# A change to a kernel

A Trainium2 kernel in raw Bass. Each change is traced through the code before it is run; then its result is given, and at the end why.

## The inputs

From the reference program:

~~~python
kernel_name = 'mk_seq_preln_d2_jaxref_r8_88d67a'
~~~

The reference program's inputs, by name, type and shape:

~~~text
L0_attn_x: float32 [16, 256, 128]
L0_attn_Wqkv: float32 [1536, 128]
L0_attn_Wo: float32 [128, 512]
L0_ffn_W1: float32 [8, 128, 512]
L0_ffn_b1: float32 [8, 512]
L0_ffn_W2: float32 [8, 512, 128]
L0_ffn_b2: float32 [8, 128]
L0_ffn_Wr: float32 [128, 8]
L0_ffn_br: float32 [8]
L1_attn_w_attn: float32 [128, 384]
L1_attn_w_proj: float32 [128, 128]
L1_ffn_Wg: float32 [128, 8]
L1_ffn_W1: float32 [8, 128, 256]
L1_ffn_W2: float32 [8, 256, 128]
~~~

## The kernel

This version passes the check below. Parts that the changes do not touch are left out, as marked.

~~~python
import numpy as np
import concourse.bass as bass
from concourse import mybir
from contextlib import ExitStack
P = 128
B, T, D = 16, 256, 128
NTOK = B * T
NT = NTOK // P
# ... lines 9 to 15 stand in the diff
C0, C1 = F0 // P, F1 // P
H1, DH1 = 16, 8
KV = H1 * DH1 * DH1
CAP = NTOK // E
LN_EPS = 1e-5
LA_EPS = 1e-6
MAXT = NT + E - 1
ROW = D + 4
MEAN, RSTD, GATE, ID = D, D + 1, D + 2, D + 3
W0R = F0 + C0 * D + C0 + D
W1R = F1 + C1 * D
# ... lines 27 to 33 stand in the diff
    sorted0 = nc.dram_tensor("sorted0", (MAXT * P, ROW), fp32, kind="Internal").ap()
    sorted1 = nc.dram_tensor("sorted1", (MAXT * P, ROW), fp32, kind="Internal").ap()
    x_mid = nc.dram_tensor("x_mid", (NTOK, D), fp32, kind="Internal").ap()
    x_mid_tiles = x_mid.rearrange("(t p) d -> p t d", p=P)
    ctx = ExitStack()
    with ctx:
        def sb(name, shape, dt=fp32):
            return ctx.enter_context(nc.sbuf_tensor(name, shape, dt))
        def sem(name):
# ... lines 43 to 51 stand in the diff
        wr_sb = sb("wr_sb", [P, E])
        br_sb = sb("br_sb", [P, E])
        wattn_sb = sb("wattn_sb", [P, 3 * D])
        wproj_sb = sb("wproj_sb", [P, D])
# ... lines 56 to 58 left out
        pad = sb("pad", [P, ROW])
        bits_sb = sb("bits_sb", [P, NBITS], i32)
        n_tok = sb("n_tok", [P, 2, TB, D])
        nT = sb("nT", [P, 2, T])
# ... lines 63 to 74 stand in the diff
        mv = sb("mv", [P, NT, 2])
        ve = sb("ve", [P, NT])
        sd = sb("sd", [P, NT])
        rt = sb("rt", [P, NT])
# ... lines 79 to 97 left out
        base = sb("base", [P, E])
# ... lines 99 to 119 left out
        ph = sb("ph", [P, 4, 2 * D])
        lv = sb("lv", [P, 2, D])
        kv = arena[:, 0:4 * KV].rearrange("p (n c) -> p n c", n=4)
# ... lines 123 to 129 stand in the diff
        bank = [ctx.enter_context(nc.psum_tensor(f"bank{i}", [P, 512], fp32)) for i in range(8)]
        loaded_c = sem("loaded_c")
        loaded_x = sem("loaded_x")
        loaded_a = sem("loaded_a")
        loaded_w = sem("loaded_w")
        padded = sem("padded")
        const_done = sem("const_done")
        pool_const = sem("pool_const")
# ... lines 138 to 140 left out
        pool_passed, dve_passed = sem("pool_passed"), sem("dve_passed")
        yb_ready, l_red, l_eps, l_rec = sem("yb_ready"), sem("l_red"), sem("l_eps"), sem("l_rec")
        block = ctx.enter_context(nc.Block())
        def wait(eng, s, value):
            if isinstance(value, int) and value <= 0:
                return
            eng.wait_ge(s, value)
        def wait_apart(eng, s, value, passed):
            eng.wait_ge(s, value)
            eng.sem_inc(passed, 1)
        def steady(eng, head, tail, total, body, unroll=2):
            last = head + (total - head - tail) // unroll * unroll
            for k in range(head):
                body(k, k % unroll, k // unroll)
            with eng.Fori(head // unroll, last // unroll) as i:
                for j in range(unroll):
                    body(i * unroll + j, j, i)
            for k in range(last, total):
                body(k, k % unroll, k // unroll)
        def within(k, lo, hi):
            return not isinstance(k, int) or lo <= k < hi
        def bc(ap, shape):
            return ap.to_broadcast(shape)
        ident_f, ident_b = cf[:, IDENT:IDENT + P], cb[:, IDENT:IDENT + P]
        upto_f, ones_f = cf[:, UPTO:UPTO + P], cf[:, ONES:ONES + P]
        before_b, ones_b, mask_b = cb[:, BEFORE:BEFORE + P], cb[:, ONES:ONES + P], cb[:, MASK:MASK + P]
        names = dict(
# ... lines 168 to 183 stand in the diff
                      "rank_ps", "slot_ready", "scattered", "ge_ready", "cnt_ps",
                      "row_in", "row_used", "w_copied", "fn_ready", "ft_ps", "ft_sb", "h_ps", "h_sb", "y_ps",
                      "y_out", "y_sent"):
# ... lines 187 to 193 left out
        l = {n: sem("l_" + n) for n in ("x", "n", "t_ps", "t_sb", "qkv", "exp", "relu", "v", "phi", "kv", "cum",
                                        "mul", "y", "yt_ps", "yt_sb", "pr", "res")}
        @block.sync
        def _(sp):
            sp.dma_start(cf[:, :], consts).then_inc(loaded_c, 16)
# ... lines 199 to 206 stand in the diff
                with sp.Fori(0, MAXT) as t:
                    sp.dma_start(dst[bass.ts(t, P), :], pad[:, :]).then_inc(padded, 16)
            for dst, src in ((wr_sb, wr), (br_sb, br), (w0_sb, w0), (wattn_sb, wattn), (wproj_sb, wproj),
                             (wg_sb, wg), (w1_sb, w1), (bits_sb, bits)):
                sp.dma_start(dst[:], src).then_inc(loaded_w, 16)
            for r, src in ((0, sorted0), (1, sorted1)):
                sp.wait_ge(rs("scattered", r), 16 * NT)
                def load_rows(k, k4, turn):
                    wait(sp, y_sent[r][k4], 16 * turn)
                    sp.dma_start(xr[:, k4, :], src[bass.ts(k, P), :]).then_inc(row_in[r][k4], 16)
                steady(sp, 4, 1, MAXT, load_rows, 4)
                if r == 0:
                    for k4 in range(4):
                        sp.wait_ge(y_sent[0][k4], 16 * sent(k4))
                    for c in range(4):
                        sp.dma_start(xt[:, 8 * c:8 * c + 8, 0:D], x_mid_tiles[:, 8 * c:8 * c + 8, :]).then_inc(l["x"], 16)
            for k4 in range(4):
                sp.wait_ge(y_sent[1][k4], 16 * sent(k4))
        @block.gpsimd
# ... lines 226 to 232 stand in the diff
            pool.iota(ewt[:, :], pattern=[[-1, E]], base=E, channel_multiplier=0,
# ... lines 234 to 249 stand in the diff
                for t in range(NT):
                    pool.indirect_dma_start(dst, bass.IndirectOffsetOnAxis(ap=slots[:, t:t + 1].bitcast(u32), axis=0),
                                            xt[:, t, :], None).then_inc(rs("scattered", r), 16)
                target = (x_mid, out)[r]
                def send(k, k4, turn):
                    wait_apart(pool, rs("y_out", r), k + 1, pool_passed)
                    pool.indirect_dma_start(target, bass.IndirectOffsetOnAxis(ap=xr[:, k4, ID:ID + 1].bitcast(u32), axis=0),
                                            yo[:, k4 % 2, :], None, bounds_check=NTOK - 1, oob_is_err=False)\
                        .then_inc(y_sent[r][k4], 16)
                steady(pool, 4, 1, MAXT, send, 4)
# ... lines 260 to 280 stand in the diff
                    wait(pe, S["nt_sb"], b + 1)
                g_wait(b, use)
                pair0, isk = 2 * (use // 2), use % 2
                for j in range(2):
                    col = (isk * NPAIR + pair0 + j) * P
                    mm = pe.matmul(G[use % 2][:, j * T:(j + 1) * T], wqkv_sb[:, col:col + P], nT[:, u, :],
                                   start=True, stop=True)
                mm.then_inc(S["g_full"], 1)
            def project_v(b, u, use):
                g_wait(b, use)
# ... lines 291 to 349 stand in the diff
                if n == 0:
# ... lines 351 to 364 stand in the diff
                    if within(b, 0, B):
                        scores(b, u, h)
                    if h >= 2:
                        if within(b, 0, B):
# ... lines 369 to 383 stand in the diff
            def route_logits(r, w):
                def group(g, u):
                    wait(pe, rs("rn_ready", r), g + 1)
                    wait(pe, rs("rt_sb", r), g - 1)
                    for j in range(4):
                        mm = pe.transpose(bank[u][:, j * P:(j + 1) * P], rn[:, u, j, :], ident_f)
                    mm.then_inc(rs("rt_ps", r), 1)
                def logits(g, u):
                    wait(pe, rs("rt_sb", r), g + 1)
                    for j in range(4):
                        mm = pe.matmul(Lb[:, bass.ds((4 * g + j) * E, E)], rnT[:, u, j * P:(j + 1) * P], w[:, :],
                                       start=True, stop=True)
                    mm.then_inc(rs("lg_done", r), 1)
# ... lines 397 to 406 left out
            def experts(r, F):
                C = F // P
                def rows_across(k, u):
                    wait(pe, rs("fn_ready", r), k + 1)
                    wait(pe, rs("ft_sb", r), k - 1)
                    pe.transpose(bank[u][:, 0:P], fn[:, u, :], ident_f).then_inc(rs("ft_ps", r), 1)
                def up(k, u, k4):
# ... lines 414 to 416 left out
                    for c in range(C):
                        mm = pe.matmul(bank[2 + u][:, c * P:(c + 1) * P], wb[:, k4, c * P:(c + 1) * P], fnT[:, u, :],
                                       start=True, stop=True)
                    mm.then_inc(rs("h_ps", r), 1)
                def down(k, u, k4):
                    wait(pe, rs("h_sb", r), k + 1)
                    wait(pe, rs("y_out", r), k - 1)
                    for c in range(C):
                        mm = pe.matmul(bank[4 + u][:, 0:D], hT[:, u, c * P:(c + 1) * P],
                                       wb[:, k4, F + c * D:F + (c + 1) * D], start=(c == 0), stop=(c == C - 1))
                    mm.then_inc(rs("y_ps", r), 1)
# ... lines 428 to 440 left out
            def l_turn(k, u):
                wait(pe, l["n"], k + 1)
                wait(pe, l["t_sb"], k)
                pe.transpose(bank[7][:, 0:P], ln[:, u, :], ident_f).then_inc(l["t_ps"], 1)
# ... lines 445 to 462 left out
            def l_turn_y(k, u):
                wait(pe, l["y"], k + 1)
                pe.transpose(bank[u][:, P:2 * P], yl[:, u, :], ident_f).then_inc(l["yt_ps"], 1)
            def l_project(k, u):
                wait(pe, l["yt_sb"], k + 1)
                wait(pe, l["res"], k - 1)
                pe.matmul(bank[u][:, 2 * P:3 * P], ylT[:, u, :], wproj_sb[:, :], start=True, stop=True)\
                    .then_inc(l["pr"], 1)
            def linear_attention(i, k4, turn):
                u = k4 % 2
                if within(i, 1, NT + 1):
                    l_qkv(i - 1, 1 - u)
                if within(i, 2, NT + 2):
                    l_cumulate(i - 2, u, (k4 - 2) % 4)
                if within(i, 3, NT + 3):
                    l_turn_y(i - 3, 1 - u)
                    l_project(i - 3, 1 - u)
                if within(i, 0, NT):
                    l_turn(i, u)
            steady(pe, 8, 3, NT + 3, linear_attention, 4)
# ... lines 483 to 490 left out
        def _(act):
            def deviations(n):
                act.wait_ge(var_ready, n)
                act.activation(sd[:, :], ve[:, :], ACT.Sqrt).then_inc(sd_ready, 1)
            deviations(1)
# ... lines 496 to 537 stand in the diff
                    u = g % 2
                    act.wait_ge(rs("rt_ps", r), g + 1)
                    wait(act, rs("lg_done", r), g - 1)
                    act.activation(rnT[:, u, :], bank[u][:, :], ACT.Copy).then_inc(rs("rt_sb", r), 1)
                act.wait_ge(rs("exp_in", r), 1)
                act.activation(rc[:, :, :], rb[:, :, :], ACT.Exp).then_inc(rs("exp_out", r), 1)
            def experts(r, F):
                C = F // P
                act.preload_act_table(ACT.Gelu)
                def hidden(k, k4, turn):
# ... lines 548 to 550 left out
                    if r == 0:
                        for c in range(C):
                            ins = act.activation(hT[:, u, c * P:(c + 1) * P], bank[2 + u][:, c * P:(c + 1) * P], ACT.Gelu,
                                                 bias=wb[:, k4, F + C * D + c:F + C * D + c + 1])
                    else:
                        ins = act.activation(hT[:, u, 0:F], bank[2 + u][:, 0:F], ACT.Gelu)
                    ins.then_inc(rs("h_sb", r), 1)
                steady(act, 4, 1, MAXT, hidden, 4)
# ... lines 559 to 562 left out
            act.preload_act_table(ACT.Exp)
            def linear_attention(i, k4, turn):
                u = k4 % 2
                if within(i, 1, NT + 1):
                    k, v = i - 1, 1 - u
                    qkv = bank[6]
                    wait(act, l["qkv"], k + 1)
                    wait(act, l["phi"], k - 1)
                    act.activation(ex[:, v, :], qkv[:, 0:2 * D], ACT.Exp).then_inc(l["exp"], 1)
                    act.activation(rl[:, v, :], qkv[:, 0:2 * D], ACT.Relu).then_inc(l["relu"], 1)
                    wait(act, l["kv"], k - 1)
                    act.activation(lv[:, v, :], qkv[:, 2 * D:3 * D], ACT.Copy).then_inc(l["v"], 1)
                if within(i, 3, NT + 3):
                    k, v = i - 3, 1 - u
                    wait(act, l["yt_ps"], k + 1)
                    act.activation(ylT[:, v, :], bank[v][:, P:2 * P], ACT.Copy).then_inc(l["yt_sb"], 1)
                if within(i, 0, NT):
                    wait(act, l["t_ps"], i + 1)
                    act.activation(lnT[:, u, :], bank[7][:, 0:P], ACT.Copy).then_inc(l["t_sb"], 1)
            steady(act, 8, 3, NT + 3, linear_attention, 4)
# ... lines 583 to 586 left out
        def _(dve):
            links = [0]
            def link(ins):
                links[0] += 1
                ins.then_inc(chain, 1)
                dve.wait_ge(chain, links[0])
            def normalise_stats():
# ... lines 594 to 600 left out
                dve.tensor_scalar(ve[:, :], mv[:, :, 1], LN_EPS, None, ALU.add).then_inc(var_ready, 1)
            def normalise_rstd(n):
                dve.wait_ge(sd_ready, n)
                link(dve.reciprocal(rt[:, :], sd[:, :]))
                link(dve.tensor_tensor(nrt[:, :], rt[:, :], rt[:, :], ALU.mult))
                link(dve.tensor_tensor(nrt[:, :], nrt[:, :], ve[:, :], ALU.mult))
                link(dve.tensor_scalar(nrt[:, :], nrt[:, :], -0.5, 1.5, ALU.mult, ALU.add))
                link(dve.tensor_tensor(xt[:, :, RSTD], rt[:, :], nrt[:, :], ALU.mult))
            def normalise(dst, row):
# ... lines 610 to 622 stand in the diff
                    ins = normalise(n_tok[:, u, tb, :], xt_row(TB * b + tb))
                ins.then_inc(S["n_ready"], 1)
# ... lines 625 to 702 stand in the diff
            FULL = [P, E, NT]
            def over_e(a):
                return a.rearrange("p e t -> p t e")
            def per_token(a):
                return bc(a[:, None, :], FULL)
            def per_expert(a):
                return bc(a[:, :, None], FULL)
            def logits(r):
                for g in range(NT // 4):
                    u = g % 2
                    wait(dve, rs("rt_ps", r), g - 1)
                    for j in range(4):
                        ins = normalise(rn[:, u, j, :], xt[:, 4 * g + j, :])
                    ins.then_inc(rs("rn_ready", r), 1)
                dve.wait_ge(rs("lg_done", r), NT // 4)
                ps = Lb[:, 0:NT * E].rearrange("p (t e) -> p e t", e=E)
                if r == 0:
                    link(dve.tensor_tensor(lg[:, :, :], ps, per_expert(br_sb[:, :]), ALU.add))
                else:
                    link(dve.tensor_copy(lg[:, :, :], ps))
                link(dve.tensor_reduce(tm[:, :], over_e(lg[:, :, :]), AX.X, ALU.max))
                dve.tensor_tensor(rb[:, :, :], lg[:, :, :], per_token(tm[:, :]), ALU.subtract).then_inc(rs("exp_in", r), 1)
            def first_equal(values):
                link(dve.tensor_tensor(ra[:, :, :], values, per_token(tm[:, :]), ALU.is_equal))
                link(dve.tensor_tensor(ra[:, :, :], ra[:, :, :], per_expert(ewt[:, :]), ALU.mult))
                link(dve.tensor_reduce(tn[:, :], over_e(ra[:, :, :]), AX.X, ALU.max))
# ... lines 729 to 755 left out
            def experts(r, F, width, weights):
                C = F // P
                def prepare(k, u, k4, turn):
# ... lines 759 to 762 left out
                    wait(dve, row_in[r][k4], 16 * (turn + 1))
                    wait(dve, rs("ft_ps", r), k - 1)
                    normalise(fn[:, u, :], xr[:, k4, :]).then_inc(rs("fn_ready", r), 1)
                def evacuate(k, u):
                    wait(dve, rs("ft_ps", r), k + 1)
                    wait(dve, rs("h_ps", r), k - 1)
                    dve.tensor_copy(fnT[:, u, :], bank[u][:, 0:P]).then_inc(rs("ft_sb", r), 1)
                def finish(k, u, k4, turn):
                    wait(dve, rs("y_ps", r), k + 1)
                    wait(dve, y_sent[r][(k4 - 2) % 4], 16 * (turn + 1 if k4 >= 2 else turn))
                    y = bank[4 + u][:, 0:D]
                    if r == 0:
                        b2 = F + C * D + C
                        dve.tensor_tensor(yb[:, u, :], y, wb[:, k4, b2:b2 + D], ALU.add).then_inc(yb_ready, 1)
                        wait(dve, yb_ready, k + 1)
                        y = yb[:, u, :]
                    dve.scalar_tensor_tensor(out=yo[:, u, :], in0=y, scalar=xr[:, k4, GATE:GATE + 1],
                                             in1=xr[:, k4, 0:D], op0=ALU.mult, op1=ALU.add).then_inc(rs("y_out", r), 1)
# ... lines 781 to 795 left out
            link(dve.tensor_reduce(tn[:, :], over_e(rc[:, :, :]), AX.X, ALU.add))
            link(dve.reciprocal(xt[:, :, GATE], tn[:, :]))
# ... lines 798 to 806 left out
            def l_features(k, u, k4):
                wait(dve, l["relu"], k + 1)
                wait(dve, l["cum"], k - 2)
                dve.scalar_tensor_tensor(out=ph[:, k4, :], in0=ex[:, u, :], scalar=1.0, in1=rl[:, u, :],
                                         op0=ALU.min, op1=ALU.add).then_inc(l["phi"], 1)
            def l_outer(k, u, k4):
                wait(dve, l["phi"], k + 1)
                wait(dve, l["v"], k + 1)
                shape = [P, H1, DH1, DH1]
                kk = ph[:, k4, D:2 * D].rearrange("p (h i) -> p h i", h=H1)
                vk = lv[:, u, :].rearrange("p (h j) -> p h j", h=H1)
                dve.tensor_tensor(kv[:, k4, :].rearrange("p (h i j) -> p h i j", h=H1, i=DH1),
                                  bc(kk[:, :, :, None], shape), bc(vk[:, :, None, :], shape), ALU.mult).then_inc(l["kv"], 1)
            def l_read(k, u, k4):
                wait(dve, l["cum"], k + 1)
                wait(dve, l["y"], k)
                q = ph[:, k4, 0:D].rearrange("p (h i) -> p h i", h=H1)
                for c in range(2):
                    hs = slice(c * H1 // 2, (c + 1) * H1 // 2)
                    shape = [P, H1 // 2, DH1, DH1]
                    state = bank[2 + 2 * u + c][:, :].rearrange("p (h i j) -> p h i j", h=H1 // 2, i=DH1)
                    o = mm_[:, c * 512:(c + 1) * 512].rearrange("p (h j i) -> p h i j", h=H1 // 2, i=DH1)
# ... lines 829 to 841 stand in the diff
                                  bc(rdn[:, :, None], [P, H1, DH1]), ALU.mult).then_inc(l["y"], 1)
            def l_residual(k, u):
                wait(dve, l["pr"], k + 1)
                row = xt_row(k)
                dve.tensor_tensor(row[:, 0:D], bank[u][:, 2 * P:3 * P], row[:, 0:D], ALU.add).then_inc(l["res"], 1)
            def linear_attention(i, k4, turn):
                u = k4 % 2
                if within(i, 0, NT):
                    l_norm(i, u)
                if within(i, 1, NT + 1):
                    l_features(i - 1, 1 - u, (k4 - 1) % 4)
                    l_outer(i - 1, 1 - u, (k4 - 1) % 4)
                if within(i, 2, NT + 2):
                    l_read(i - 2, u, (k4 - 2) % 4)
                if within(i, 3, NT + 3):
                    l_residual(i - 3, 1 - u)
            steady(dve, 8, 3, NT + 3, linear_attention, 4)
# ... lines 859 to 863 left out
            link(dve.tensor_reduce(tn[:, :], over_e(rc[:, :, :]), AX.X, ALU.add))
            link(dve.reciprocal(tm[:, :], tn[:, :]))
            link(dve.tensor_tensor(lg[:, :, :], rc[:, :, :], per_token(tm[:, :]), ALU.mult))
            link(dve.memset(thr[:, :], 0))
            with dve.Fori(0, NBITS) as n:
                def step(ins, j):
                    ins.then_inc(search, 1)
                    dve.wait_ge(search, 5 * n + j)
                step(dve.tensor_tensor(cand[:, :], thr[:, :], bc(bits_sb[:, bass.ds(n, 1)], [P, E]), ALU.bitwise_or), 1)
                step(dve.tensor_tensor(ra[:, :, :], lg[:, :, :], per_expert(cand[:, :].bitcast(fp32)), ALU.is_ge), 2)
# ... lines 874 to 876 left out
                dve.tensor_scalar(keep[:, :], Cb[:, 0:E], float(CAP), None, ALU.is_ge).then_inc(search, 1)
# ... lines 878 to 882 left out
            link(dve.tensor_scalar(need[:, :], cnt[:, :], -1.0, float(CAP), ALU.mult, ALU.add))
# ... lines 884 to 886 left out
            link(dve.tensor_tensor(rd[:, :, :], rd[:, :, :], oh[:, :, :], ALU.mult))
            link(dve.tensor_tensor(rc[:, :, :], rc[:, :, :], rd[:, :, :], ALU.add))
            link(dve.tensor_reduce(tm[:, :], over_e(rc[:, :, :]), AX.X, ALU.max))
            link(dve.tensor_scalar(tm[:, :], tm[:, :], -1.0, 1.0, ALU.mult, ALU.add))
            link(dve.tensor_tensor(rc[:, :, :], rc[:, :, :], per_token(tm[:, :]), ALU.max))
            link(dve.tensor_tensor(ra[:, :, :], lg[:, :, :], rc[:, :, :], ALU.mult))
            link(dve.scalar_tensor_tensor(out=rb[:, :, :], in0=rc[:, :, :], scalar=-1.0, in1=ra[:, :, :],
                                          op0=ALU.add, op1=ALU.add))
            link(dve.tensor_reduce(tm[:, :], over_e(rb[:, :, :]), AX.X, ALU.max))
# ... lines 896 to 900 left out
def _constants():
    f = np.float32
    i, j = np.arange(P)[:, None], np.arange(P)[None, :]
    mats = [i == j, i <= j, i < j, np.ones((P, P)), np.where(j > i, NEG, 0.0)]
    consts = np.concatenate([np.asarray(m, f) for m in mats], axis=1)
    pos = np.arange(T, dtype=f)[:, None]
    div = np.exp(np.arange(0, DH0, 2, dtype=f) * f(-np.log(10000.0) / DH0))
# ... lines 908 to 920 stand in the diff
    def rows(m, c):
        return np.asarray(m).reshape(E, c, P, D).transpose(2, 0, 1, 3).reshape(P, E, c * D)
    w0 = np.concatenate([
        np.asarray(a["L0_ffn_W1"]).transpose(1, 0, 2),
        rows(a["L0_ffn_W2"], C0),
        np.asarray(a["L0_ffn_b1"]).reshape(E, C0, P).transpose(2, 0, 1),
        np.broadcast_to(np.asarray(a["L0_ffn_b2"])[None], (P, E, D)),
# ... lines 928 to 934 stand in the diff
def kernel(**inputs):
    import concourse.bacc as bacc
    from concourse.bass_utils import run_bass_kernel_spmd as run
    nc = bacc.Bacc("TRN2", target_bir_lowering=False, num_devices=1)
    arrays = {f"in_{k}": np.ascontiguousarray(v) for k, v in _layout(inputs).items()}
    args = [nc.dram_tensor(k, v.shape, mybir.dt.from_np(v.dtype), kind="ExternalInput").ap() for k, v in arrays.items()]
    out = nc.dram_tensor("out", (NTOK, D), mybir.dt.float32, kind="ExternalOutput").ap()
    build_model(nc, *args, out)
    r = run(nc, [arrays], core_ids=[0])
    return r.results[0]["out"].reshape(B, T, D)
~~~

## The check

Each version is built for the chip and then run in the instruction-level simulator with its race detector on. The run must end, and the outputs must be finite and agree with the reference within bounds. A version can fail by a data race, a semaphore race, a deadlock, NaN or inf, wrong values, a read of memory that it has not written, or a refusal by the build. The simulator fills memory that was never written with NaN and refuses most reads of bytes that still belong to an earlier tile. The race detector takes semaphore waits and drains, with what follows from them, as order. Queue order serves between TensorE's matmuls and transposes, except in the row-tile case below; on another engine it does not order a compute instruction's write after an earlier compute instruction's read, whatever the distance. It also counts as data races, when nothing orders them, two engines on one PSUM bank and 32-partition quadrant, reads included; two matmuls from different row tiles of one tiling mode into one bank and quadrant; and two Pool instructions in which different Q7 cores both read or both write the same 16 partitions, the cores being counted from each operand's start partition. A wait on an engine's compute instruction covers its earlier compute instructions. Most reads of SBUF or PSUM bytes last written under another tensor's name are refused, padding included.

## Change 1, to the kernel above

~~~diff
--- before.py
+++ after.py
@@ -9,7 +9,6 @@
 TB = T // P
 H0, DH0 = 8, 64
 NPAIR = H0 // 2
-VW = DH0 + 1
 SCALE0 = DH0 ** -0.5
 E = 8
 F0, F1 = 512, 256
@@ -27,7 +26,7 @@
 IDENT, UPTO, BEFORE, ONES, MASK, NCONST = 0, P, 2 * P, 3 * P, 4 * P, 5 * P
 NEG = -3.0e38
 NBITS = 30
-def build_model(nc, x_in, consts, pos, sel, wqkv, wo, w0, wr, br, wattn, wproj, wg, w1, bits, out):
+def build_model(nc, x_in, consts, pos, wqkv, wo, w0, wr, br, wattn, wproj, wg, w1, bits, out):
     fp32, bf16, i32, u32 = mybir.dt.float32, mybir.dt.bfloat16, mybir.dt.int32, mybir.dt.uint32
     ALU, ACT, AX = mybir.AluOpType, mybir.ActivationFunctionType, mybir.AxisListType
     x_tiles = x_in.rearrange("(t p) d -> p t d", p=P)
@@ -43,9 +42,7 @@
             return ctx.enter_context(nc.semaphore(name))
         cf = sb("cf", [P, NCONST])
         cb = sb("cb", [P, NCONST], bf16)
-        sel_f = sb("sel_f", [2 * H0, H0 * P])
-        sel_b = sb("sel_b", [2 * H0, H0 * P], bf16)
-        pos_sb = sb("pos_sb", [P, T])
+        pos_sb = sb("pos_sb", [P, 2, T])
         wqkv_sb = sb("wqkv_sb", [P, 3 * H0 * DH0])
         wo_sb = sb("wo_sb", [P, NPAIR, D])
         w0_sb = sb("w0_sb", [P, E, W0R])
@@ -63,12 +60,12 @@
         arena = sb("arena", [P, 2 * (H0 + NPAIR) * T])
         qz = arena[:, 0:2 * H0 * T].rearrange("p (u h t) -> p u h t", u=2, h=H0)
         kp = arena[:, 2 * H0 * T:].rearrange("p (u j t) -> p u j t", u=2, j=NPAIR)
-        vv = sb("vv", [P, 2, TB, H0, VW])
-        mneg = sb("mneg", [P, 2, TB, H0])
-        m16 = sb("m16", [P, 2, TB, 2 * H0], bf16)
-        mT = sb("mT", [2 * H0, 2, 3 * P], bf16)
+        vv = sb("vv", [P, 2, TB, H0 * DH0])
+        mneg = sb("mneg", [P, 2, H0, 3])
+        pr = sb("pr", [P, 2, 3, P])
         pT = sb("pT", [P, 4, 3, P])
-        rden = sb("rden", [P, TB, 4])
+        den = sb("den", [P, 2, TB, H0])
+        rden = sb("rden", [P, TB, H0])
         attn = sb("attn", [P, 2, TB, H0 * DH0])
         aT = sb("aT", [P, TB, NPAIR, P])
         stats = sb("stats", [P, NT, 6])
@@ -123,7 +120,7 @@
         mm_ = arena[:, 4 * KV:5 * KV]
         mz = sb("mz", [P, D])
         num = sb("num", [P, D])
-        den = sb("den", [P, H1])
+        lden = sb("lden", [P, H1])
         rdn = sb("rdn", [P, H1])
         yl = sb("yl", [P, 2, D])
         ylT = sb("ylT", [P, 2, P])
@@ -168,16 +165,12 @@
             var_ready="variances (VectorE)", sd_ready="deviations (ScalarE)", n_stats="mean and rstd",
             n_ready="normalised rows", nt_ps="their transposes in PSUM", nt_sb="and in SBUF",
             g_full="a result in the G banks", g_dve="VectorE read a G bank", g_act="ScalarE read a G bank",
-            m_hi="", m_split="", mt_ps="", mt_sb="", e_full="", p_exp="", p_masked="", o_full="", r_done="",
-            an_done="", at_full="", at_sb="", proj_full="", res_done="",
+            s_full="scores in PSUM", max_red="", max_done="", p_exp="probabilities", pt_ps="", pt_sb="",
+            o_full="", r_done="", an_done="", at_ps="", at_sb="", proj_full="", res_done="",
         )
         S = {n: sem(n) for n in names}
         var_ready, sd_ready, n_stats = S["var_ready"], S["sd_ready"], S["n_stats"]
-        G, Eb, Ob, Tb, Pb = bank[0:2], bank[2:4], bank[4:6], bank[6], bank[7]
-        GUSE = 12
-        MT_COL = 256
-        DVE_USES = [0, 1, 2, 3, 6, 7, 8, 9, 10, 11]
-        ACT_USES = [4, 5]
+        G, Sb, Ob, PTb, Mb = bank[0:2], bank[2:4], bank[4:6], bank[6], bank[7]
         route_sems = {}
         for r in (0, 1):
             for n in ("rn_ready", "rt_ps", "rt_sb", "lg_done", "lg_free", "exp_in", "exp_out", "oh_ready",
@@ -199,8 +192,7 @@
             sp.dma_start(xt[:, 0:8, 0:D], x_tiles[:, 0:8, :]).then_inc(loaded_x, 16)
             sp.dma_start(xt[:, 8:NT, 0:D], x_tiles[:, 8:NT, :]).then_inc(loaded_x, 16)
             sp.dma_start(wqkv_sb[:, :], wqkv).then_inc(loaded_a, 16)
-            sp.dma_start(pos_sb[:, :], pos).then_inc(loaded_a, 16)
-            sp.dma_start(sel_f[:, :], sel).then_inc(loaded_a, 16)
+            sp.dma_start(pos_sb[:, :, :], pos).then_inc(loaded_a, 16)
             sp.dma_start(wo_sb[:, :, :], wo).then_inc(loaded_a, 16)
             sp.wait_ge(pad_ready, 1)
             for dst in (sorted0, sorted1):
@@ -226,7 +218,6 @@
         def _(pool):
             pool.memset(pad[:, :], 0.0).then_inc(pool_const, 1)
             pool.memset(qz[:, :, :, :], 0.0).then_inc(pool_const, 1)
-            pool.memset(vv[:, :, :, :, DH0:VW], 1.0).then_inc(pool_const, 1)
             pool.memset(tile0[:, :, :], 1.0).then_inc(pool_const, 1)
             pool.memset(one8[:, :], 1.0).then_inc(pool_const, 1)
             pool.iota(xt[:, :, ID].bitcast(i32), pattern=[[P, NT]], base=0, channel_multiplier=1).then_inc(pool_const, 1)
@@ -234,16 +225,9 @@
                       allow_small_or_imprecise_dtypes=True).then_inc(pool_const, 1)
             pool.iota(k128[:, :], pattern=[[P, MAXT]], base=0, channel_multiplier=0,
                       allow_small_or_imprecise_dtypes=True).then_inc(pool_const, 1)
-            pool.wait_ge(pool_const, 8)
+            pool.wait_ge(pool_const, 7)
             pool.memset(tile0[:, :, 0:1], 0.0).then_inc(pool_const, 1)
             pool.iota(pad[:, ID:ID + 1].bitcast(i32), pattern=[[0, 1]], base=NTOK, channel_multiplier=0).then_inc(pad_ready, 1)
-            def mask_probs(b, u, turn):
-                for h in range(H0):
-                    wait_apart(pool, S["p_exp"], H0 * b + h + 1, pool_passed)
-                    blk = pT[:, h % 4, 0:3:2, :]
-                    pool.affine_select(out=blk, in_=blk, compare_op=ALU.is_ge, fill=0.0, base=0,
-                                       pattern=[[0, 2], [1, P]], channel_multiplier=-1).then_inc(S["p_masked"], 1)
-            steady(pool, 2, 2, B, mask_probs)
             pool.wait_ge(padded, 16 * 2 * MAXT)
             for r, dst in ((0, sorted0), (1, sorted1)):
                 pool.wait_ge(rs("slot_ready", r), 1)
@@ -260,21 +244,21 @@
         @block.tensor
         def _(pe):
             pe.wait_ge(const_done, 1)
-            pe.wait_ge(loaded_a, 16 * 4)
-            pe.wait_ge(pool_const, 9)
+            pe.wait_ge(loaded_a, 16 * 3)
+            pe.wait_ge(pool_const, 8)
             def g_wait(b, use):
-                prev, pb = (use - 2, b) if use >= 2 else (use - 2 + GUSE, b - 1)
+                prev, pb = (use - 2, b) if use >= 2 else (use + 4, b - 1)
                 if isinstance(pb, int) and pb < 0:
                     return
-                if prev in DVE_USES:
-                    wait(pe, S["g_dve"], len(DVE_USES) * pb + DVE_USES.index(prev) + 1)
+                if prev < 4:
+                    wait(pe, S["g_dve"], 4 * pb + prev + 1)
                 else:
-                    wait(pe, S["g_act"], len(ACT_USES) * pb + ACT_USES.index(prev) + 1)
+                    wait(pe, S["g_act"], 2 * pb + prev - 3)
             def transpose_norm(b, u):
                 wait(pe, S["n_ready"], b + 1)
-                wait(pe, S["nt_sb"], b)
+                wait(pe, S["res_done"], b - 1)
                 for tb in range(TB):
-                    mm = pe.transpose(Tb[:, tb * P:(tb + 1) * P], n_tok[:, u, tb, :], ident_f)
+                    mm = pe.transpose(Mb[:, tb * P:(tb + 1) * P], n_tok[:, u, tb, :], ident_f)
                 mm.then_inc(S["nt_ps"], 1)
             def project_qk(b, u, use):
                 if use == 0:
@@ -291,59 +275,47 @@
                 tb = use - 4
                 pe.matmul(G[use % 2][:, :], nT[:, u, tb * P:(tb + 1) * P], wqkv_sb[:, 2 * H0 * DH0:3 * H0 * DH0],
                           start=True, stop=True).then_inc(S["g_full"], 1)
-            def score_rows(b, u, use):
-                g_wait(b, use)
-                half, k = (use - 6) // 3, (use - 6) % 3
-                wait(pe, S["g_dve"], len(DVE_USES) * b + 2 * half + 2)
-                heads = range(4 * half, 4 * half + 4) if k == 0 else range(4 * half + 2 * (k - 1), 4 * half + 2 * k)
-                tb = 0 if k == 0 else 1
-                w = P * (tb + 1)
-                for n, h in enumerate(heads):
-                    o = G[use % 2][:, n * w:(n + 1) * w]
-                    pe.matmul(o, qz[:, u, h, tb * P:(tb + 1) * P], kp[:, u, h // 2, 0:w], start=True, stop=False)
-                    mm = pe.matmul(o[:, w - P:w], ident_b, mask_b, start=False, stop=True)
-                mm.then_inc(S["g_full"], 1)
-            def transpose_max(b, u):
-                wait(pe, S["m_split"], b + 1)
-                wait(pe, S["mt_sb"], b)
-                o = Tb[0:2 * H0, MT_COL:MT_COL + 3 * P // 2].bitcast(bf16)
-                for n, tb in enumerate((0, 1, 1)):
-                    mm = pe.transpose(o[:, n * P:(n + 1) * P], m16[:, u, tb, :], ident_b)
-                mm.then_inc(S["mt_ps"], 1)
             def scores(b, u, h):
                 if h == 0:
-                    wait(pe, S["mt_sb"], b + 1)
+                    wait(pe, S["g_dve"], 4 * b + 4)
                 wait(pe, S["p_exp"], H0 * b + h - 1)
-                o = Eb[h % 2]
-                pe.matmul(o[:, 0:3 * P], sel_b[:, h * P:(h + 1) * P], mT[:, u, :], start=True, stop=False)
-                pe.matmul(o[:, 0:T], kp[:, u, h // 2, 0:P], qz[:, u, h, :], start=False, stop=False)
-                pe.matmul(o[:, T:3 * P], kp[:, u, h // 2, P:T], qz[:, u, h, P:T], start=False, stop=True)\
-                    .then_inc(S["e_full"], 1)
+                for tb in range(TB):
+                    o = Sb[h % 2][:, tb * P:(2 * tb + 1) * P]
+                    pe.matmul(o, qz[:, u, h, tb * P:(tb + 1) * P], kp[:, u, h // 2, 0:(tb + 1) * P],
+                              start=True, stop=False)
+                    mm = pe.matmul(o[:, tb * P:(tb + 1) * P], ident_b, mask_b, start=False, stop=True)
+                mm.then_inc(S["s_full"], 1)
+            def transpose_probs(b, h):
+                wait(pe, S["p_exp"], H0 * b + h + 1)
+                wait(pe, S["pt_sb"], H0 * b + h)
+                for n in range(3):
+                    mm = pe.transpose(PTb[:, n * P:(n + 1) * P], pr[:, h % 2, n, :], ident_f)
+                mm.then_inc(S["pt_ps"], 1)
             def values(b, u, h):
-                wait(pe, S["p_masked"], H0 * b + h + 1)
-                if h % 4 == 0:
-                    wait(pe, S["an_done"], 2 * b + h // 4)
+                wait(pe, S["pt_sb"], H0 * b + h + 1)
                 if h == 0:
                     wait(pe, S["g_act"], 2 * b + 2)
-                c = (h % 4) * VW
-                pe.matmul(Ob[0][:, c:c + VW], pT[:, h % 4, 0, :], vv[:, u, 0, h, :], start=True, stop=True)
-                pe.matmul(Ob[1][:, c:c + VW], pT[:, h % 4, 1, :], vv[:, u, 0, h, :], start=True, stop=False)
-                pe.matmul(Ob[1][:, c:c + VW], pT[:, h % 4, 2, :], vv[:, u, 1, h, :], start=False, stop=True)\
+                    wait(pe, S["an_done"], b)
+                c = slice(h * DH0, (h + 1) * DH0)
+                p3 = (u * H0 + h) % 4
+                pe.matmul(Ob[0][:, c], pT[:, p3, 0, :], vv[:, u, 0, c], start=True, stop=True)
+                pe.matmul(Ob[1][:, c], pT[:, p3, 1, :], vv[:, u, 0, c], start=True, stop=False)
+                pe.matmul(Ob[1][:, c], pT[:, p3, 2, :], vv[:, u, 1, c], start=False, stop=True)\
                     .then_inc(S["o_full"], 1)
             def transpose_attn(b, u, tb):
-                wait(pe, S["an_done"], 2 * b + 2)
+                wait(pe, S["an_done"], b + 1)
                 if tb == 0:
-                    wait(pe, S["res_done"], b)
+                    wait(pe, S["nt_sb"], min(b + 2, B) if isinstance(b, int) else b + 2)
                 else:
                     wait(pe, S["at_sb"], 2 * b + 1)
                 for c in range(NPAIR):
-                    mm = pe.transpose(Pb[:, c * P:(c + 1) * P], attn[:, u, tb, c * P:(c + 1) * P], ident_f)
-                mm.then_inc(S["at_full"], 1)
+                    mm = pe.transpose(Mb[:, c * P:(c + 1) * P], attn[:, u, tb, c * P:(c + 1) * P], ident_f)
+                mm.then_inc(S["at_ps"], 1)
             def project_out(b, u):
                 wait(pe, S["at_sb"], 2 * b + 2)
                 for tb in range(TB):
                     for c in range(NPAIR):
-                        mm = pe.matmul(Pb[:, tb * P:(tb + 1) * P], aT[:, tb, c, :], wo_sb[:, c, :],
+                        mm = pe.matmul(Mb[:, tb * P:(tb + 1) * P], aT[:, tb, c, :], wo_sb[:, c, :],
                                        start=(c == 0), stop=(c == NPAIR - 1))
                 mm.then_inc(S["proj_full"], 1)
             def front(b, u, n):
@@ -351,14 +323,9 @@
                     transpose_norm(b, u)
                 elif n < 5:
                     project_qk(b, u, n - 1)
-                elif n < 7:
+                else:
                     project_v(b, u, n - 1)
-                elif n < 13:
-                    score_rows(b, u, n - 1)
-                else:
-                    transpose_max(b, u)
-            SLOT = [[0], [1, 2], [3, 4], [5, 6, 7], [8, 9], [10, 11], [12], [13]]
-            for n in range(14):
+            for n in range(7):
                 front(0, 0, n)
             def attention(b, u, turn):
                 for h in range(H0):
@@ -369,15 +336,19 @@
                             values(b, u, h - 2)
                     elif within(b, 1, B + 1):
                         values(b - 1, 1 - u, h + 6)
-                    if within(b, 0, B - 1):
-                        for n in SLOT[h]:
-                            front(b + 1, 1 - u, n)
+                    if h >= 1:
+                        if within(b, 0, B):
+                            transpose_probs(b, h - 1)
+                    elif within(b, 1, B + 1):
+                        transpose_probs(b - 1, 7)
+                    if within(b, 0, B - 1) and h < 7:
+                        front(b + 1, 1 - u, h)
                     if within(b, 1, B + 1):
                         if h == 3:
                             transpose_attn(b - 1, 1 - u, 0)
                         if h == 4:
                             transpose_attn(b - 1, 1 - u, 1)
-                        if h == 5:
+                        if h == 6:
                             project_out(b - 1, 1 - u)
             steady(pe, 2, 3, B + 1, attention)
             Lb, Rb, Cb = bank[2], bank[3], bank[4]
@@ -496,42 +467,48 @@
             act.preload_act_table(ACT.Exp)
             def copy_norm(b, u):
                 wait(act, S["nt_ps"], b + 1)
-                act.activation(nT[:, u, :], Tb[:, 0:T], ACT.Copy).then_inc(S["nt_sb"], 1)
-            def copy_v(b, u):
-                for tb in range(TB):
-                    wait(act, S["g_full"], GUSE * b + 5 + tb)
-                    act.activation(vv[:, u, tb, :, 0:DH0], G[tb][:, :].rearrange("p (h d) -> p h d", h=H0),
-                                   ACT.Copy).then_inc(S["g_act"], 1)
-            def copy_max(b, u):
-                wait(act, S["mt_ps"], b + 1)
-                act.activation(mT[:, u, :], Tb[0:2 * H0, MT_COL:MT_COL + 3 * P // 2].bitcast(bf16), ACT.Copy)\
-                    .then_inc(S["mt_sb"], 1)
+                act.activation(nT[:, u, :], Mb[:, 0:T], ACT.Copy).then_inc(S["nt_sb"], 1)
+            def copy_v(b, u, tb):
+                wait(act, S["g_full"], 6 * b + 5 + tb)
+                act.activation(vv[:, u, tb, :], G[tb][:, :], ACT.Copy).then_inc(S["g_act"], 1)
             def exps(b, u, h):
-                wait(act, S["e_full"], H0 * b + h + 1)
+                wait(act, S["max_done"], H0 * b + h + 1)
+                wait(act, S["pt_ps"], H0 * b + h - 1)
+                act.activation(pr[:, h % 2, 0, :], Sb[h % 2][:, 0:P], ACT.Exp, bias=mneg[:, u, h, 0:1],
+                               accum_out=den[:, u, 0, h:h + 1])
+                act.activation(pr[:, h % 2, 1:3, :], Sb[h % 2][:, P:3 * P].rearrange("p (n t) -> p n t", n=2), ACT.Exp,
+                               bias=mneg[:, u, h, 1:2], accum_out=den[:, u, 1, h:h + 1]).then_inc(S["p_exp"], 1)
+            def copy_probs(b, u, h):
+                wait(act, S["pt_ps"], H0 * b + h + 1)
                 wait(act, S["o_full"], H0 * b + h - 3)
-                act.activation(pT[:, h % 4, :, :], Eb[h % 2][:, 0:3 * P].rearrange("p (c t) -> p c t", c=3), ACT.Exp,
-                               scale=SCALE0).then_inc(S["p_exp"], 1)
+                act.activation(pT[:, h % 4, :, :], PTb[:, 0:3 * P].rearrange("p (n t) -> p n t", n=3), ACT.Copy)\
+                    .then_inc(S["pt_sb"], 1)
             def copy_attn(b, u, tb):
-                wait(act, S["at_full"], 2 * b + tb + 1)
-                act.activation(aT[:, tb, :, :], Pb[:, :].rearrange("p (c t) -> p c t", c=NPAIR), ACT.Copy)\
+                wait(act, S["at_ps"], 2 * b + tb + 1)
+                act.activation(aT[:, tb, :, :], Mb[:, :].rearrange("p (c t) -> p c t", c=NPAIR), ACT.Copy)\
                     .then_inc(S["at_sb"], 1)
-            act.wait_ge(pool_const, 9)
+            act.wait_ge(pool_const, 8)
             copy_norm(0, 0)
-            copy_v(0, 0)
-            copy_max(0, 0)
+            copy_v(0, 0, 0)
+            copy_v(0, 0, 1)
             def attention(b, u, turn):
                 for h in range(H0):
+                    if within(b, 0, B):
+                        exps(b, u, h)
+                    if h >= 1:
+                        if within(b, 0, B):
+                            copy_probs(b, u, h - 1)
+                    elif within(b, 1, B + 1):
+                        copy_probs(b - 1, 1 - u, 7)
                     if within(b, 0, B - 1):
                         if h == 0:
                             copy_norm(b + 1, 1 - u)
-                        if h == 3:
-                            copy_v(b + 1, 1 - u)
-                    if within(b, 0, B):
-                        exps(b, u, h)
+                        if h == 5:
+                            copy_v(b + 1, 1 - u, 0)
+                        if h == 6:
+                            copy_v(b + 1, 1 - u, 1)
                     if within(b, 1, B + 1) and h in (3, 4):
                         copy_attn(b - 1, 1 - u, h - 3)
-                if within(b, 0, B - 1):
-                    copy_max(b + 1, 1 - u)
             steady(act, 2, 3, B + 1, attention)
             def route(r):
                 for g in range(NT // 4):
@@ -610,13 +587,12 @@
                 return dve.tensor_scalar(dst, row[:, 0:D], row[:, MEAN:MEAN + 1], row[:, RSTD:RSTD + 1],
                                          ALU.subtract, ALU.mult)
             dve.wait_ge(loaded_c, 16)
-            dve.tensor_copy(cb[:, :], cf[:, :])
-            dve.wait_ge(loaded_a, 16 * 4)
-            dve.tensor_copy(sel_b[:, :], sel_f[:, :]).then_inc(const_done, 1)
+            dve.tensor_copy(cb[:, :], cf[:, :]).then_inc(const_done, 1)
+            dve.wait_ge(loaded_a, 16 * 3)
             dve.wait_ge(loaded_x, 32)
             normalise_stats()
             normalise_rstd(1)
-            dve.wait_ge(pool_const, 9)
+            dve.wait_ge(pool_const, 8)
             def norm_rows(b, u):
                 wait(dve, S["nt_ps"], b - 1)
                 for tb in range(TB):
@@ -625,78 +601,57 @@
             def xt_row(t):
                 return xt[:, t, :]
             def add_pos(b, u, use):
-                wait(dve, S["g_full"], GUSE * b + use + 1)
+                wait(dve, S["g_full"], 6 * b + use + 1)
                 ps = G[use % 2][:, :].rearrange("p (j t) -> p j t", j=2)
                 pair0 = 2 * (use // 2)
                 if use % 2:
-                    dve.tensor_tensor(kp[:, u, pair0:pair0 + 2, :], ps, bc(pos_sb[:, None, :], [P, 2, T]), ALU.add)\
+                    dve.tensor_tensor(kp[:, u, pair0:pair0 + 2, :], ps, bc(pos_sb[:, 0:1, :], [P, 2, T]), ALU.add)\
                         .then_inc(S["g_dve"], 1)
                 else:
                     for half in range(2):
                         rows = slice(64 * half, 64 * half + 64)
                         h0 = 2 * pair0 + half
-                        ins = dve.tensor_tensor(qz[rows, u, h0:h0 + 3:2, :], ps[rows], bc(pos_sb[rows, None, :], [64, 2, T]),
-                                                ALU.add)
+                        ins = dve.scalar_tensor_tensor(out=qz[rows, u, h0:h0 + 3:2, :], in0=ps[rows], scalar=SCALE0,
+                                                       in1=bc(pos_sb[rows, 1:2, :], [64, 2, T]), op0=ALU.mult, op1=ALU.add)
                     ins.then_inc(S["g_dve"], 1)
-            def row_max(b, u, use):
-                wait(dve, S["g_full"], GUSE * b + use + 1)
-                half, k = (use - 6) // 3, (use - 6) % 3
-                h0 = 4 * half if k == 0 else 4 * half + 2 * (k - 1)
-                nh = 4 if k == 0 else 2
-                dve.tensor_reduce(mneg[:, u, int(k > 0), h0:h0 + nh], G[use % 2][:, :].rearrange("p (h s) -> p h s", h=nh),
-                                  AX.X, ALU.max, negate=True).then_inc(S["g_dve"], 1)
-            def split_max(b, u):
-                wait(dve, S["g_dve"], len(DVE_USES) * (b + 1))
-                dve.tensor_copy(m16[:, u, :, 0:H0], mneg[:, u, :, :]).then_inc(S["m_hi"], 1)
-                wait(dve, S["m_hi"], b + 1)
-                dve.tensor_tensor(m16[:, u, :, H0:2 * H0], mneg[:, u, :, :], m16[:, u, :, 0:H0], ALU.subtract)\
-                    .then_inc(S["m_split"], 1)
-            def divide(b, u, half):
-                wait(dve, S["o_full"], H0 * b + 4 * half + 4)
+            def row_max(b, u, h):
+                wait(dve, S["s_full"], H0 * b + h + 1)
+                dve.tensor_reduce(mneg[:, u, h, :], Sb[h % 2][:, 0:3 * P].rearrange("p (n s) -> p n s", n=3),
+                                  AX.X, ALU.max, negate=True).then_inc(S["max_red"], 1)
+                wait(dve, S["max_red"], H0 * b + h + 1)
+                dve.tensor_tensor(mneg[:, u, h, 1:2], mneg[:, u, h, 1:2], mneg[:, u, h, 2:3], ALU.min)\
+                    .then_inc(S["max_done"], 1)
+            def divide(b, u):
+                wait(dve, S["o_full"], H0 * (b + 1))
+                dve.reciprocal(rden[:, :, :], den[:, u, :, :]).then_inc(S["r_done"], 1)
+                wait(dve, S["r_done"], b + 1)
                 for tb in range(TB):
-                    ps = Ob[tb][:, 0:4 * VW].rearrange("p (h d) -> p h d", h=4)
-                    ins = dve.reciprocal(rden[:, tb, :], ps[:, :, DH0])
-                ins.then_inc(S["r_done"], 1)
-                wait(dve, S["r_done"], 2 * b + half + 1)
-                for tb in range(TB):
-                    ps = Ob[tb][:, 0:4 * VW].rearrange("p (h d) -> p h d", h=4)
-                    o = attn[:, u, tb, half * 4 * DH0:(half + 1) * 4 * DH0].rearrange("p (h d) -> p h d", h=4)
-                    ins = dve.tensor_tensor(o, ps[:, :, 0:DH0], bc(rden[:, tb, :, None], [P, 4, DH0]), ALU.mult)
+                    ins = dve.tensor_tensor(attn[:, u, tb, :].rearrange("p (h d) -> p h d", h=H0),
+                                            Ob[tb][:, :].rearrange("p (h d) -> p h d", h=H0),
+                                            bc(rden[:, tb, :, None], [P, H0, DH0]), ALU.mult)
                 ins.then_inc(S["an_done"], 1)
             def residual(b, u):
                 wait(dve, S["proj_full"], b + 1)
                 rows = xt[:, bass.ds(TB * b, TB), 0:D]
-                dve.tensor_tensor(rows, Pb[:, 0:TB * D].rearrange("p (t d) -> p t d", t=TB), rows, ALU.add)\
+                dve.tensor_tensor(rows, Mb[:, 0:TB * D].rearrange("p (t d) -> p t d", t=TB), rows, ALU.add)\
                     .then_inc(S["res_done"], 1)
             norm_rows(0, 0)
             norm_rows(1, 1)
             for use in range(4):
                 add_pos(0, 0, use)
-            for use in range(6, 12):
-                row_max(0, 0, use)
-            split_max(0, 0)
             def attention(b, u, turn):
-                more = within(b, 0, B - 1)
-                if more:
-                    add_pos(b + 1, 1 - u, 0)
-                    add_pos(b + 1, 1 - u, 1)
-                if within(b, 1, B + 1):
-                    divide(b - 1, 1 - u, 1)
-                if more:
-                    add_pos(b + 1, 1 - u, 2)
-                    add_pos(b + 1, 1 - u, 3)
-                    for use in (6, 7, 8, 9):
-                        row_max(b + 1, 1 - u, use)
-                if within(b, 0, B):
-                    divide(b, u, 0)
-                if more:
-                    for use in (10, 11):
-                        row_max(b + 1, 1 - u, use)
-                    split_max(b + 1, 1 - u)
-                if within(b, 1, B + 1):
-                    residual(b - 1, 1 - u)
-                if within(b, 0, B - 2):
-                    norm_rows(b + 2, u)
+                for h in range(H0):
+                    if within(b, 0, B):
+                        row_max(b, u, h)
+                    if h == 1 and within(b, 1, B + 1):
+                        divide(b - 1, 1 - u)
+                    if 1 <= h <= 4 and within(b, 0, B - 1):
+                        add_pos(b + 1, 1 - u, h - 1)
+                    if h == 6:
+                        if within(b, 0, B - 2):
+                            norm_rows(b + 2, u)
+                    if h == 7 and within(b, 1, B + 1):
+                        residual(b - 1, 1 - u)
             steady(dve, 2, 3, B + 1, attention)
             dve.wait_ge(S["res_done"], B)
             Lb, Rb, Cb = bank[2], bank[3], bank[4]
@@ -829,13 +784,13 @@
                     dve.tensor_tensor(o, state, bc(q[:, hs, :, None], shape), ALU.mult)
                 dve.tensor_tensor(mz[:, :], bank[u][:, 3 * P:4 * P], ph[:, k4, 0:D], ALU.mult).then_inc(l["mul"], 1)
                 wait(dve, l["mul"], k + 1)
-                dve.tensor_reduce(den[:, :], mz[:, :].rearrange("p (h i) -> p h i", h=H1), AX.X, ALU.add)
+                dve.tensor_reduce(lden[:, :], mz[:, :].rearrange("p (h i) -> p h i", h=H1), AX.X, ALU.add)
                 dve.tensor_reduce(num[:, :], mm_[:, :].rearrange("p (g i) -> p g i", i=DH1), AX.X, ALU.add)\
                     .then_inc(l_red, 1)
                 wait(dve, l_red, k + 1)
-                dve.tensor_scalar(den[:, :], den[:, :], LA_EPS, None, ALU.add).then_inc(l_eps, 1)
+                dve.tensor_scalar(lden[:, :], lden[:, :], LA_EPS, None, ALU.add).then_inc(l_eps, 1)
                 wait(dve, l_eps, k + 1)
-                dve.reciprocal(rdn[:, :], den[:, :]).then_inc(l_rec, 1)
+                dve.reciprocal(rdn[:, :], lden[:, :]).then_inc(l_rec, 1)
                 wait(dve, l_rec, k + 1)
                 wait(dve, l["yt_ps"], k - 1)
                 dve.tensor_tensor(yl[:, u, :].rearrange("p (h j) -> p h j", h=H1), num[:, :].rearrange("p (h j) -> p h j", h=H1),
@@ -908,13 +863,9 @@
     ang = pos * div
     pe = np.stack([np.sin(ang), np.cos(ang)], axis=-1).reshape(T, DH0).T
     pos2 = np.concatenate([pe, pe], axis=0).astype(f)
-    sel = np.zeros((2 * H0, H0, P), f)
-    for h in range(H0):
-        sel[h, h] = 1
-        sel[H0 + h, h] = 1
-    return consts, pos2, sel.reshape(2 * H0, H0 * P)
+    return consts, np.stack([pos2, pos2 * f(SCALE0)], axis=1)
 def _layout(a):
-    consts, pos, sel = _constants()
+    consts, pos = _constants()
     w = np.asarray(a["L0_attn_Wqkv"]).reshape(H0, 3, DH0, D)
     wqkv = np.ascontiguousarray(w.transpose(3, 1, 0, 2).reshape(D, 3 * H0 * DH0))
     wo = np.ascontiguousarray(np.asarray(a["L0_attn_Wo"]).T.reshape(NPAIR, P, D).transpose(1, 0, 2))
@@ -928,7 +879,7 @@
     ], axis=2)
     w1 = np.concatenate([np.asarray(a["L1_ffn_W1"]).transpose(1, 0, 2), rows(a["L1_ffn_W2"], C1)], axis=2)
     return dict(
-        x=np.asarray(a["L0_attn_x"]).reshape(NTOK, D), consts=consts, pos=pos, sel=sel, wqkv=wqkv, wo=wo, w0=w0,
+        x=np.asarray(a["L0_attn_x"]).reshape(NTOK, D), consts=consts, pos=pos, wqkv=wqkv, wo=wo, w0=w0,
         wr=np.asarray(a["L0_ffn_Wr"]), br=np.ascontiguousarray(np.broadcast_to(np.asarray(a["L0_ffn_br"])[None], (P, E))),
         wattn=np.asarray(a["L1_attn_w_attn"]), wproj=np.asarray(a["L1_attn_w_proj"]), wg=np.asarray(a["L1_ffn_Wg"]), w1=w1,
         bits=np.ascontiguousarray(np.broadcast_to((1 << np.arange(NBITS - 1, -1, -1)).astype(np.int32)[None], (P, NBITS))))
~~~

### Trace

1. The diff, in order.
- Constants: `VW` goes.
- Signature: `sel` goes.
- SBUF: `sel_f`, `sel_b`, `m16` and `mT` go. `pos_sb` is [P,2,T], `vv` loses its ones column, `mneg` is [P,2,H0,3], `pr` and `den` are new, `rden` is wider.
- Linear attention: its `den` becomes `lden`.
- Semaphores: `s_full`, `max_red`, `max_done`, `pt_ps`, `pt_sb`, `at_ps` are new. Banks: G 0-1, Sb 2-3, Ob 4-5, PTb 6, Mb 7.
- SP: one load fewer on `loaded_a`. Pool: one memset and `mask_probs` go.
- PE: `g_wait` uses 6 uses per batch; `transpose_norm`, `scores`, `transpose_probs`, `values`, `transpose_attn` and `project_out` are new or moved; 7 front parts.
- ACT: exps with bias and accumulator, `copy_probs`, moved copies.
- DVE: scaled q, `row_max` on Sb, one `divide` per batch, moved `residual`.
- Host: `pos` is stacked, `sel` removed.

2. Counts. `loaded_a` has wqkv, pos and wo, so 48, matching `16 * 3`. `pool_const` has pad, qz, tile0, one8 and three iotas, 7 before the wait, and the second tile0 memset makes 8. Both constants agree.

3. New operands. Host pos is (128,2,256), matching `pos_sb`. The q path reads PSUM in0, a float scalar and an SBUF in1 from the same rows; only one tensor input is from PSUM. Exp writes SBUF, with a [P,1] bias from SBUF. All have legal engine and memory pairs.

4. Arithmetic of scores. For tb=0, `o` is columns 0:128; for tb=1 it is 128:384. The mask lands on `o[:, tb*P:(tb+1)*P]`, i.e. 0:128 and 256:384. The tb=1 `start=True` clears the bank's bits, yet tb=0's group is finished and its data stays. Row maxima 0, 1 and 2 are formed and `ALU.min` merges the negated last two. q and pos both carry SCALE0, so bias = -max without a scale is consistent.

5. Sb banks. Does PE write while DVE or ACT reads? `scores(b,h)` waits `p_exp >= 8b+h-1`, the exps of h-2; those waited `max_done`, after the reduce. That chain covers both readers.

6. `pr` and PTb. `exps(h)` waits `pt_ps >= 8b+h-1`, the transposes of h-2, before it rewrites `pr[h%2]`. `transpose_probs(h)` waits `pt_sb >= 8b+h`, the copy of h-1. `copy_probs(h)` waits `o_full >= 8b+h-3`, the values of h-4, before `pT[h%4]`. In `values`, `(u*8+h)%4` equals h%4, the slot written.

7. `den`, `rden`, `mneg`. Queue order on VectorE does not protect a write after a read. Reciprocal of batch b+1 waits `o_full >= 8(b+2)`; `values(b+1,0)` waited `an_done >= b+1`, the divide of b. So `rden` is ordered. `mneg[u,h]` is rewritten after `s_full`, itself behind exps of earlier batches. `den[u]` is rewritten by exps(b+2) after a `max_done` that follows divide(b).

8. G banks. `use + 4` for use 0 and 1 gives prev 4 and 5, waiting `g_act` 2pb+1 and 2pb+2. Uses 2 to 5 wait `g_dve` 4b+1 to 4b+4. With four VectorE and two ScalarE increments per batch, these are exact.

9. Bank 7 now serves four jobs. Could `transpose_attn(b-1,0)` overwrite it before `copy_norm(b+1)` has read it? Its own wait is `nt_sb >= b+1`, only copy_norm(b). However, at h=1 the same queue passed `project_qk(b+1,...,0)`, which waits `nt_sb >= b+2`. For b=15 no front exists and the wait is 16. The overwrite is ordered.

10. The other new wait on bank 7 is in `transpose_norm`: `wait(pe, S["res_done"], b - 1)`. Which residual does it ask for? Only `residual` increments `res_done`, once per batch, so residual(k) brings the value k+1. In `attention(b)` the call is `front(b + 1, 1 - u, h)` at h=0, so the argument is b+1 and the wait is `res_done >= b`, meaning residual(b-1).

11. When is residual(b-1) produced? On DVE in `attention(b)` at h=7, behind `proj_full >= b`. That comes from `project_out(b-1)`, placed on PE in `attention(b)` at h=6, later in the same queue than the h=0 wait.

12. By hand. Prologue: transpose_norm(0) waits -1, skipped. attention(0), h=0: transpose_norm(1) waits 0, skipped by `value <= 0`; `project_out` is not within range. attention(1), h=0: scores(1,0), values(0,6), transpose_probs(0,7), then front(2,...,0) waits `n_ready >= 3` and `res_done >= 1`.
- `n_ready`: norm_rows(0), (1), then norm_rows(2) in DVE attention(0) at h=6; 3 is reached.
- `res_done`: 0. Residual(0) needs `proj_full >= 1`, from PE attention(1) at h=6, which PE has not reached.
DVE finishes row_max(1,0), then row_max(1,1) waits `s_full >= 10` while only 9 scores have been issued. ACT finishes exps(1,0) and copy_probs(0,7), then `copy_norm(2,0)` waits `nt_ps >= 3`, which is exactly the blocked transpose. All three engines stand.

13. Is anything able to free it? The sole increment of `res_done` is in `residual`, and the sole increment of `proj_full` in `project_out`. Both calls are printed. A middle trip, b=7, has the same shape: wait 7, residual(6) only later in that trip. The final residual is never reached.

14. Does anything fail in attention(0) first? Its waits are met: scores(0,0) has `g_dve` 4 from the prologue, front(1) part 3 at h=3 has add_pos(1,...,0) from DVE h=1, exps(0,h) runs behind row_max, and copy_v(1) follows project_v. Transpose_norm(1) rewrites bank 7 after `nt_sb >= 1`. No unordered pair appeared among the printed lines.

15. Weighing. Data hand-offs on Sb, pr, PTb, pT, den and G close with their waits. The circular wait PE (`res_done >= 1`) → DVE residual(0) → PE project_out(0) does not depend on timing and is met in the second batch. The forecast is that the kernel stops there on every schedule.

Verdict before the run: it deadlocks (chance of passing: 3 in 100).

### Result

The version deadlocked.

~~~text
DeadlockException: Deadlock detected!
simulate(): machine quiescent with 46 timeline(s) still parked — deadlock:
  core 0 I-242: parked on SemWait { wait: SyncWait { sync_type: semaphore, id: 147, ant_name: Some("slot_ready0"), wait_mode: sem_ge_imm, wait_value: Some(1), wait_reg: None }, receive_overhead_ns: 8 }
  core 0 I-2470: parked on SemWait { wait: SyncWait { sync_type: semaphore, id: 120, ant_name: Some("nt_ps"), wait_mode: sem_ge_imm, wait_value: Some(3), wait_reg: None }, receive_overhead_ns: 8 }
  core 0 I-3365: parked on SemWait { wait: SyncWait { sync_type: semaphore, id: 125, ant_name: Some("s_full"), wait_mode: sem_ge_imm, wait_value: Some(10), wait_reg: None }, receive_overhead_ns: 7 }
[cut]
~~~

## Trying a fix

Steps 10 to 13 found this fault. I-2470 is copy_norm(2) parked on nt_ps 3, and I-3365 is row_max(1,1) parked on s_full 10; slot_ready0 is Pool waiting downstream. The printed message is cut before any line for PE's res_done wait. The count is one batch too high.

~~~diff
--- before.py
+++ after.py
@@ -257,5 +257,5 @@
             def transpose_norm(b, u):
                 wait(pe, S["n_ready"], b + 1)
-                wait(pe, S["res_done"], b - 1)
+                wait(pe, S["res_done"], b - 2)
                 for tb in range(TB):
                     mm = pe.transpose(Mb[:, tb * P:(tb + 1) * P], n_tok[:, u, tb, :], ident_f)
~~~

In attention(b), transpose_norm(b+1) now asks res_done >= b-1, residual(b-2), produced in the previous trip after project_out(b-2), the last writer of bank 7. No cycle remains. Earlier ACT reads are covered by the nt_sb and at_sb waits PE passed. In trip 15, without a front, an_done of divide(14) covers residual(13). The risk is a fault in the ACT accumulator or a left-out line that the early stop hid; the recounted waits show none. Chance of passing: 90 in 100.

The patched version passed the check.

The pass confirms that the `res_done` cycle is gone and that no fault was hidden behind it in the simulator; the patched version was not run on a chip. The patch cures the fault: one wait value moves back one batch, the bank layout stays, and no part of the change is given up. No left-out line was guessed at. No other printed place needs the same mend.

## Why change 1 failed

The deciding rule comes from the code: an engine runs its stream in order, so a wait cannot be met when the only increment follows from work placed behind it on that same engine. A chip would hang too; that is not run. Before the change the norm transposes used `Tb` and waited on `nt_sb`, while the projection used `Pb`, where `transpose_attn` waited on `res_done`; no norm transpose waited on `res_done`.

The trace in hindsight. Steps 10 to 13 decided it and hold: the shifted argument turns `b - 1` into a wait for residual(b-1), and the parked waits forecast by hand for DVE and ACT are in the message. Step 9's doubt about `transpose_attn` closes correctly, and the patched version passed with that wait unchanged. The failing run settles only the deadlock, since it stopped in the second batch. The pass of the patched version supports the orderings of later trips that steps 5 to 9 argued from the code.

To carry over. When a change adds a wait, as for the previous user of a merged PSUM bank, substitute the call's shifted batch index and check that the awaited increment does not depend on work placed later in the waiting engine's own stream, in the same trip or in a later one.
